# A change to a kernel

A Trainium2 kernel in raw Bass. Each change is traced through the code before it is run; then its result is given, and at the end why.

## The inputs

From the reference program:

~~~python
kernel_name = 'mk_lm_tower_d1_tok_ids512_r4_702f9e'
~~~

The reference program's inputs, by name, type and shape:

~~~text
x: int32 [4, 512]
fside_BS_event_times: float32 [4, 512]
mask_BS_i1_0: int32 [4, 512]
L0_tok_type_emb: float32 [32, 128]
L0_tok_Wq: float32 [4, 4, 128, 128]
L0_tok_bq: float32 [4, 4, 128]
L0_tok_Wk: float32 [4, 4, 128, 128]
L0_tok_bk: float32 [4, 4, 128]
L0_tok_Wv: float32 [4, 4, 128, 128]
L0_tok_bv: float32 [4, 4, 128]
L0_tok_Wo: float32 [4, 4, 128, 128]
L0_tok_bo: float32 [4, 4, 128]
L0_tok_ln_scale: float32 [4, 4, 128]
L0_tok_ln_bias: float32 [4, 4, 128]
L0_tok_final_scale: float32 [128]
L0_tok_final_bias: float32 [128]
L0_ffn_switch_w: float32 [16, 128]
L0_ffn_switch_b: float32 [16]
L0_ffn_expert_w: float32 [16, 128, 128]
L0_ffn_expert_b: float32 [16, 128]
~~~

## The kernel

This version passes the check below. Parts that the changes do not touch are left out, as marked.

~~~python
from contextlib import ExitStack
import numpy as np
import concourse.bass as bass
from concourse import mybir
F32 = mybir.dt.float32
F32R = mybir.dt.float32r
BF16 = mybir.dt.bfloat16
I32 = mybir.dt.int32
U32 = mybir.dt.uint32
ALU = mybir.AluOpType
ACT = mybir.ActivationFunctionType
AX = mybir.AxisListType
P = 128
B, S = 4, 512
NC = S // P
NT = B * NC
H, L, V, E = 4, 4, 32, 16
NG = H * L
NU = NG * B
CAP = int(1.2 * B * S / E)
EPS = 1e-5
NEG = -1e9
SCALE = 1.0 / np.sqrt(P)
BIG = 1.5 * 2.0 ** 23
TWO_PI = 2.0 * np.pi
PI1 = 6.28125
PI2 = float(np.float32(np.round((TWO_PI - PI1) * 2 ** 20) / 2 ** 20))
PI3 = float(TWO_PI - PI1 - PI2)
PI_MAX = 3.1415925
NORMS = [(0, "heads"), (0, "y"), (1, "heads"), (1, "y"), (2, "heads"), (2, "y"), (3, "heads"), (0, "x3"),
         (3, "y"), (1, "x3"), (2, "x3"), (3, "x3")]
TURNS = [(0, "y"), (1, "y"), (2, "y"), (0, "x3"), (3, "y"), (1, "x3"), (2, "x3"), (3, "x3")]
ROW_BQ, ROW_BK, ROW_BV, ROW_LNB, ROW_LNS, ROW_EB, ROW_SW, ROW_END = 0, 16, 32, 48, 64, 80, 96, 112
C_ID, C_IOTA, C_DIV, C_FOLD, C_TRI, C_END = 0, 128, 145, 209, 337, 465
def shape_constants():
    c = np.zeros((P, C_END), np.float32)
    c[:, C_ID:C_ID + P] = np.eye(P)
    fold = np.eye(P)
    fold[0, 1:] = -1.0
    fold[:, 0] = 0.0
    c[:, C_FOLD:C_FOLD + P] = fold
    c[:, C_TRI:C_TRI + P] = np.triu(np.ones((P, P)))
    rate = (2.0 * np.arange(P // 2)).astype(np.float32) * np.float32(-np.log(10000.0) / P)
    c[:, C_DIV:C_DIV + P // 2] = np.exp(rate)
    c[:, C_IOTA:C_IOTA + E] = np.arange(E)
    c[:, C_IOTA + E] = np.arange(P)
    return c
def tower(nc, ids, times, mask, type_emb, Wq, bq, Wk, bk, Wv, bv, Wo, bo, ln_scale, ln_bias,
          final_scale, final_bias, switch_w, switch_b, expert_w, expert_b, const, out):
    with ExitStack() as ctx:
        def sb(name, shape, dt=F32):
            return ctx.enter_context(nc.sbuf_tensor(name, shape, dt))
        def sem(name):
            return ctx.enter_context(nc.semaphore(name))
        bank = [ctx.enter_context(nc.psum_tensor(f"bank{i}", [P, 512], F32)) for i in range(8)]
        SC = bank[0:2]
        SA = bank[2:4]
        TB = bank[4]
        XB = bank[5]
        OB = [t[:, 0:258].rearrange("p (c d) -> p c d", c=2) for t in bank[6:8]]
        EMB = [bank[i] for i in (1, 2, 3, 7)]
        LOGIT = TB[:, 0:NC * E].rearrange("p (c e) -> p c e", e=E)
        CUM = TB[:, 0:NC * E].rearrange("p (c e) -> p c e", e=E)
        K = sb("K", [P, C_END])
        ident = K[:, C_ID:C_ID + P]
        negident = sb("negident", [P, P], BF16)
        tri = sb("tri", [P, P], BF16)
        ones = sb("ones", [P, P], BF16)
        rows = sb("rows", [ROW_END, P])
        time_rows = sb("time_rows", [NT, P])
        mask_rows = sb("mask_rows", [NT, P])
        time_cols = sb("time_cols", [P, NT])
        mask_cols = sb("mask_cols", [P, NT])
        cols = sb("cols", [P, ROW_END])
        mask_i = sb("mask_i", [NT, P], I32)
        mask_b = sb("mask_b", [P, B * S], I32)
        key_mask = sb("key_mask", [P, B, S])
        masked_all = sb("masked_all", [P, B])
        some_key = sb("some_key", [P, B])
        key_bias = sb("key_bias", [P, NT])
        fin_s = sb("fin_s", [P, P])
        fin_b = sb("fin_b", [P, P])
        sw_b = sb("sw_b", [P, 1])
        half = sb("half", [P, NC])
        eps_in = sb("eps_in", [P, NC])
        eps_sum = sb("eps_sum", [P, NC])
        ids_b = sb("ids_b", [V, B * S], I32)
# ... lines 88 to 91 left out
        X = sb("X", [P, H, B, S])
        w_raw = sb("w_raw", [P, 4, P])
        bo_row = sb("bo_row", [1, P])
        fold_t = sb("fold_t", [P, P])
        lncol = sb("lncol", [P, 2])
        bias3 = sb("bias3", [P, 3])
        w_til = sb("w_til", [P, 3, P])
        g_hi = sb("g_hi", [P, P], F32R)
        g_lo = sb("g_lo", [P, P], F32R)
        wvo = sb("wvo", [P, P])
        stats = sb("stats", [P, NC, 6])
        mv = [sb(f"mv{i}", [P, NC, 2]) for i in range(2)]
# ... lines 104 to 145 left out
        onehot_ready, emb_ready, angle_ready, wave_ready = map(sem, "onehot_ready emb_ready angle_ready wave_ready".split())
        x_ready, key_mask_ready, some_ready, mask_ready, setup = map(
            sem, "x_ready key_mask_ready some_ready mask_ready setup".split())
        x_copied = [sem(f"x_copied{b}") for b in range(B)]
        lncol_ready, fold_ready, w1_ready, w1_copied = map(sem, "lncol_ready fold_ready w1_ready w1_copied".split())
        bias3_ready, w_til_ready, w2_ready, w2_copied, w_ready = map(
            sem, "bias3_ready w_til_ready w2_ready w2_copied w_ready".split())
        stats_ready, mv_ready, veps_ready, rstd_ready, z_ready = map(
            sem, "stats_ready mv_ready veps_ready rstd_ready z_ready".split())
# ... lines 155 to 169 left out
        def unit(g, j, ahead):
            gg, b = g + (j + ahead) // B, (j + ahead) % B
            if isinstance(gg, int) and not 0 <= gg < NG:
                return None
            return gg, b, gg * B + b
        def next_pair(g):
            return None if isinstance(g, int) and g + 1 >= NG else g + 1
        def last_pair(g):
            return isinstance(g, int) and g == NG - 1
        def at_least(eng, s, n):
            if not isinstance(n, int) or n > 0:
                eng.wait_ge(s, n)
        def apart(eng, s, n):
            at_least(eng, s, n)
            if not isinstance(n, int):
                eng.sem_inc(passed, 1)
        def run_steps(step):
            def run(eng):
                for g in (-1, 0):
                    for j in range(B):
                        step(g, j)
                with eng.Fori(1, NG - 1) as g:
                    for j in range(B):
                        step(g, j)
                for j in range(B):
                    step(NG - 1, j)
                step(NG, 0)
            return run
        block = ctx.enter_context(nc.Block())
        @block.sync
        def _(sp):
# ... lines 201 to 208 left out
            def step(g, j):
                gw = next_pair(g)
                if j == 0 and gw is not None:
                    at_least(sp, w_ready, gw)
                    i = (gw % H) * L + gw // H
                    for k, w in enumerate((Wq, Wk, Wv, Wo)):
                        v = w.rearrange("h l a b -> (h l) a b")
                        sp.dma_start(w_raw[:, k, :], v[bass.ds(i, 1), :, :].rearrange("o a b -> a (o b)")).then_inc(ld_w, 16)
                    sp.dma_start(bo_row[:, :], bo.rearrange("h l d -> (h l) d")[bass.ds(i, 1), :]).then_inc(ld_w, 16)
                if isinstance(g, int) and g == -1 and j == 0:
                    sp.dma_start(ew[:, :, :], expert_w.rearrange("e f d -> f e d")).then_inc(ld_tail, 16)
                    sp.dma_start(fin_s[:, :], final_scale.unsqueeze(0).to_broadcast([P, P])).then_inc(ld_tail, 16)
                    sp.dma_start(fin_b[:, :], final_bias.unsqueeze(0).to_broadcast([P, P])).then_inc(ld_tail, 16)
                if isinstance(g, int) and (g, j) in ((-1, 1), (-1, 2), (-1, 3), (0, 0)):
                    b = g * B + j + 3
                    sp.wait_ge(x_ready, b + 1)
                    sp.dma_start(X[:, 1:H, b, :], X[:, 0:1, b, :].to_broadcast([P, H - 1, S])).then_inc(x_copied[b], 16)
            run_steps(step)(sp)
            for j in range(NT):
                sp.wait_ge(acc_ready, j + 1)
                sp.dma_start(out.rearrange("b (c p) d -> (b c) p d", p=P)[j], acc_out[j % 2][:, :]).then_inc(stored[j % 2], 16)
            for s in stored:
                sp.wait_ge(s, 16 * NT // 2)
        @block.tensor
        def _(pe):
            pe.wait_ge(ld_times, 32)
            pe.wait_ge(ld_const, 16)
            pe.transpose(bank[0][:, 0:NT], time_rows[:, :], K[0:NT, C_ID:C_ID + NT])
            pe.wait_ge(mask_rows_ready, 1)
            pe.transpose(bank[0][:, NT:2 * NT], mask_rows[:, :], K[0:NT, C_ID:C_ID + NT]).then_inc(times_turned, 1)
            pe.wait_ge(rows_ready, 1)
            pe.transpose(TB[:, 0:ROW_END], rows[:, :], K[0:ROW_END, C_ID:C_ID + ROW_END]).then_inc(cols_turned, 1)
            pe.wait_ge(onehot_ready, 1)
            for b in range(B):
                for c in range(NC):
                    mm = pe.matmul(EMB[b][:, c * P:(c + 1) * P],
                                   onehot[:, (b * NC + c) * P:(b * NC + c + 1) * P], emb[:, :],
                                   start=True, stop=True)
                mm.then_inc(emb_ready, 1)
            def scores(u, kc):
                g, b, n = u
                at_least(pe, exp_done, NC * n + kc - 1)
                if kc == 0:
                    at_least(pe, tl_ready, n + 1)
                    if isinstance(g, int) and n == 0:
                        pe.wait_ge(x_ready, B)
                ks = slice(kc * P, (kc + 1) * P)
                o = SC[kc % 2][:, :]
                pe.matmul(o, zh[b][:, ks], th[b % 2][:, :], start=True, stop=False)
                pe.matmul(o, zh[b][:, ks], tl[b % 2][:, :], start=False, stop=False)
                pe.matmul(o, zl[b][:, ks], th[b % 2][:, :], start=False, stop=True).then_inc(sc_ready, 1)
            def times_values(u, kc):
                g, b, n = u
                at_least(pe, exp_done, NC * n + kc + 1)
                if kc == 0:
                    at_least(pe, x_updated, n)
                for c in range(NC):
                    mm = pe.matmul(OB[c // 2][:, c % 2, :], prob[kc][:, c * P:(c + 1) * P],
                                   val[b][:, kc, :], start=(kc == 0 and c % 2 == 0), stop=(kc == NC - 1),
                                   skip_group_check=True)
                mm.then_inc(av_done, 1)
            def rough_scores(u, c):
                g, b, n = u
                if c == 0:
                    at_least(pe, th_ready, n + 1)
                    if isinstance(g, int) and n == 0:
                        pe.wait_ge(x_ready, 3)
                at_least(pe, max_ready, NC * n + c - 1)
                pe.matmul(SA[c % 2][:, :], th[b % 2][:, c * P:(c + 1) * P], zh[b][:, :],
                          start=True, stop=True).then_inc(sa_ready, 1)
            def turn_z(u):
                g, b, n = u
                at_least(pe, z_ready, n + 1)
                at_least(pe, v_copied, n)
                for c in range(NC):
                    mm = pe.transpose(XB[:, c * P:(c + 1) * P], z[b % 2][:, c, :], ident)
                mm.then_inc(zt_ready, 1)
            def values(u):
                g, b, n = u
                at_least(pe, zt_copied, n + 1)
                at_least(pe, w_ready, g + 1)
                for c in range(NC):
                    mm = pe.matmul(XB[:, c * P:(c + 1) * P], zT[b][:, c * P:(c + 1) * P], wvo[:, :],
                                   start=True, stop=True)
                mm.then_inc(v_ready, 1)
            def project(u):
                g, b, n = u
                at_least(pe, zlo_ready, n + 1)
                at_least(pe, tl_ready, n)
                pe.matmul(TB[:, :], g_hi[:, :], zh[b][:, :], start=True, stop=False)
                pe.matmul(TB[:, :], g_hi[:, :], zl[b][:, :], start=False, stop=False)
                pe.matmul(TB[:, :], g_lo[:, :], zh[b][:, :], start=False, stop=True).then_inc(t_ready, 1)
            def inject(u):
                g, b, n = u
                at_least(pe, max_ready, NC * (n + 1))
                for c in range(NC):
                    mm = pe.matmul(TB[0:1, c * P:(c + 1) * P], mcol[:, c:c + 1], negident[:, :],
                                   start=False, stop=True, skip_group_check=True)
                mm.then_inc(inj_ready, 1)
            def fold_1(gw, n2):
                at_least(pe, fold_ready, gw + 1)
                at_least(pe, ld_w, 80 * (gw + 1))
                if n2:
                    at_least(pe, zt_copied, n2[2] + 1)
                for k in range(3):
                    mm = pe.matmul(XB[:, k * P:(k + 1) * P], w_raw[:, k, :], fold_t[:, :], start=True, stop=True)
                mm.then_inc(w1_ready, 1)
            def fold_2(gw):
                at_least(pe, w_til_ready, gw + 1)
                at_least(pe, v_copied, gw * B - 1)
                pe.matmul(XB[:, 0:P], w_til[:, 0, :], w_til[:, 1, :], start=True, stop=True)
                pe.matmul(XB[:, P:2 * P], w_til[:, 2, :], w_raw[:, 3, :], start=True, stop=True).then_inc(w2_ready, 1)
            def turn_experts(q):
                pe.wait_ge(ew_folded, 4)
                if q:
                    pe.wait_ge(ew_ready, q)
                for k in range(4):
                    mm = pe.transpose(XB[:, k * P:(k + 1) * P], ew[:, 4 * q + k, :], ident)
                mm.then_inc(ew_turned, 1)
            def step(g, j):
                last, now, nxt, nxt2 = (unit(g, j, a) for a in (-1, 0, 1, 2))
                gw = next_pair(g)
                if now: scores(now, 0)
                if j == 2 and gw is not None: fold_2(gw)
                if last: times_values(last, 2)
                if nxt: rough_scores(nxt, 0)
                if j == 2 and gw is not None:
                    at_least(pe, w_ready, gw + 1)
                if last_pair(g) and j >= 2: turn_experts(2 * j - 4)
                if nxt2: turn_z(nxt2)
                if nxt: rough_scores(nxt, 1)
                if last: times_values(last, 3)
                if now: scores(now, 1)
                if nxt: rough_scores(nxt, 2)
                if j == 1 and gw is not None:
                    at_least(pe, v_copied, gw * B - 1)
                    fold_1(gw, nxt2)
                if nxt: rough_scores(nxt, 3)
                if now: scores(now, 2)
                if nxt2:
                    if j == 1 and gw is not None:
                        at_least(pe, w1_copied, g + 2)
                    values(nxt2)
                if last_pair(g) and j >= 2: turn_experts(2 * j - 3)
                if nxt: inject(nxt)
                if now: times_values(now, 0)
                if now: scores(now, 3)
                if now: times_values(now, 1)
                if nxt2: project(nxt2)
            run_steps(step)(pe)
            def turn_rows(b, what):
                i = TURNS.index((b, what))
                if i == 0:
                    pe.wait_ge(ew_ready, 4)
                pe.wait_ge(*((y_ready, b + 1) if what == "y" else (x3_ready, b + 1)))
                if i:
                    pe.wait_ge(turned_copied, i)
                for c in range(NC):
                    mm = pe.transpose(XB[:, c * P:(c + 1) * P], val[b][:, c, 0:P] if what == "y" else x3[:, b * NC + c, :], ident)
                mm.then_inc(turned, 1)
            def tail_values(b, kc):
                pe.wait_ge(tail_exp, NC * b + kc + 1)
                if kc == 0:
                    pe.wait_ge(*((h1_ready, b) if b else (x_updated, NU)))
                for c in range(NC):
                    mm = pe.matmul(OB[c // 2][:, c % 2, :], prob[kc][:, c * P:(c + 1) * P], val[b][:, kc, :],
                                   start=(kc == 0 and c % 2 == 0), stop=(kc == NC - 1), skip_group_check=True)
                mm.then_inc(tail_av, 1)
            def tail_scores(b, kc):
                if kc == 0:
                    pe.wait_ge(turned_copied, TURNS.index((b, "y")) + 1)
                if NC * b + kc >= 2:
                    pe.wait_ge(tail_exp, NC * b + kc - 1)
                pe.matmul(SC[kc % 2][:, :], ones[:, :], square[:, b, :, :], start=True, stop=False)
                pe.matmul(SC[kc % 2][:, :], zT[b][:, kc * P:(kc + 1) * P], zT[b][:, :],
                          start=False, stop=True).then_inc(tail_sc, 1)
            def attend(b):
                tail_scores(b, 0)
                tail_scores(b, 1)
                if b == 2: logits(0)
                tail_values(b, 0)
                tail_scores(b, 2)
                tail_values(b, 1)
                tail_scores(b, 3)
                if b < B - 1: turn_rows(b + 1, "y")
                if b == 3: logits(1)
                tail_values(b, 2)
                tail_values(b, 3)
            def logits(b):
                pe.wait_ge(turned_copied, TURNS.index((b, "x3")) + 1)
                if b:
                    pe.wait_ge(group_ready, b)
                for c in range(NC):
                    mm = pe.matmul(LOGIT[:, c, :], zT[b][:, c * P:(c + 1) * P], cols[:, ROW_SW:ROW_SW + E],
                                   start=True, stop=True)
                mm.then_inc(logit_ready, 1)
            def count_routes(b):
                pe.wait_ge(routed, b + 1)
                pe.matmul(CUM, tri[:, :], route1[:, b * NC:(b + 1) * NC, :], start=True, stop=True)
                for i in range((b + 1) * NC - 1):
                    c = max(i + 1 - b * NC, 0)
                    mm = pe.matmul(CUM[:, c:NC, :], ones[:, :], route1[:, i:i + 1, :].to_broadcast([P, NC - c, E]),
                                   start=False, stop=True, skip_group_check=True)
                mm.then_inc(cum_ready, 1)
            def turn_groups(j):
                if j < NT:
                    pe.wait_ge(xg_ready, j + 1)
                    if j >= 2:
                        pe.wait_ge(grouped_ready, j - 1)
                    for a in range(4):
                        mm = pe.transpose(SA[j % 2][:, a * P:(a + 1) * P], xg[j % 2][:, a, :], ident)
                    mm.then_inc(grouped, 1)
# ... lines 421 to 453 left out
        @block.scalar
        def _(act):
            act.dma_start(K[:, :], const).then_inc(ld_const, 16)
            act.dma_start(ids_b[:, :], ids.rearrange("b s -> (b s)").unsqueeze(0).to_broadcast([V, B * S])).then_inc(ld_ids, 16)
            act.dma_start(emb[:, :], type_emb).then_inc(ld_ids, 16)
            act.wait_ge(times_turned, 1)
            act.copy(time_cols[:, :], bank[0][:, 0:NT])
            act.copy(mask_cols[:, :], bank[0][:, NT:2 * NT]).then_inc(times_ready, 1)
            act.wait_ge(cols_turned, 1)
            act.copy(cols[:, 0:ROW_EB].rearrange("p (k l h) -> p k h l", l=L, h=H),
                     TB[:, 0:ROW_EB].rearrange("p (k h l) -> p k h l", l=L, h=H))
            act.copy(cols[:, ROW_EB:ROW_END], TB[:, ROW_EB:ROW_END]).then_inc(cols_ready, 1)
            def waves(b):
                act.wait_ge(angle_ready, b // 2 + 1)
                w = wave[:, b, :].rearrange("p (c i a) -> p c i a", c=NC, a=2)
                act.activation(w[:, :, :, 0], angle[:, b * NC:(b + 1) * NC, :], ACT.Sin)
                act.activation(w[:, :, :, 1], turns[:, b * NC:(b + 1) * NC, :], ACT.Sin, scale=-1.0, bias=half_pi[:, 0:1]).then_inc(wave_ready, 1)
            def exps(u, kc):
                g, b, n = u
                at_least(act, sc_ready, NC * n + kc + 1)
                at_least(act, av_done, NC * (n - 1) + kc + 1)
                act.activation(prob[kc][:, :], SC[kc % 2][:, :], ACT.Exp,
                               bias=key_bias[:, b * NC + kc:b * NC + kc + 1]).then_inc(exp_done, 1)
            def step(g, j):
                now, nxt, nxt2 = (unit(g, j, a) for a in (0, 1, 2))
                gw = next_pair(g)
                if isinstance(g, int) and g == -1 and j in (0, 2):
                    waves(j)
                    waves(j + 1)
                if isinstance(g, int) and (g, j) == (0, 0):
                    act.wait_ge(mask_ready, 1)
                if now: exps(now, 0)
                if j == 2 and gw is not None:
                    at_least(act, w2_ready, gw + 1)
                    act.activation(g_hi[:, :], XB[:, 0:P], ACT.Identity, scale=float(SCALE)).then_inc(w2_copied, 1)
                    act.copy(wvo[:, :], XB[:, P:2 * P]).then_inc(w2_copied, 1)
                if last_pair(g) and j >= 2: experts_high(2 * j - 4)
                if nxt2:
                    at_least(act, zt_ready, nxt2[2] + 1)
                    act.copy(zh[nxt2[1]][:, :], XB[:, :]).then_inc(zhi_ready, 1)
                    act.copy(zT[nxt2[1]][:, :], XB[:, :]).then_inc(zt_copied, 1)
                if now: exps(now, 1)
                if j == 1 and gw is not None:
                    at_least(act, w1_ready, gw + 1)
                    act.copy(w_til[:, :, :], XB[:, 0:3 * P].rearrange("p (k d) -> p k d", k=3)).then_inc(w1_copied, 1)
                if now: exps(now, 2)
                if last_pair(g) and j >= 2: experts_high(2 * j - 3)
                if nxt2:
                    at_least(act, v_ready, nxt2[2] + 1)
                    act.copy(val[nxt2[1]][:, :, 0:P], XB[:, :].rearrange("p (c d) -> p c d", c=NC)).then_inc(v_copied, 1)
                if nxt:
                    at_least(act, inj_ready, nxt[2] + 1)
                    act.activation(th[nxt[1] % 2][0:1, :], TB[0:1, :], ACT.Identity,
                                   scale=some_key[0:1, nxt[1]:nxt[1] + 1]).then_inc(row_ready, 1)
                if now: exps(now, 3)
                if nxt2:
                    if isinstance(g, int) and nxt2[2] == 0:
                        act.wait_ge(some_ready, 1)
                    at_least(act, t_ready, nxt2[2] + 1)
                    act.activation(th[nxt2[1] % 2][:, :], TB[:, :], ACT.Identity,
                                   scale=some_key[:, nxt2[1]:nxt2[1] + 1]).then_inc(th_ready, 1)
            def experts_high(q):
                act.wait_ge(ew_turned, q + 1)
                act.copy(eh[:, 4 * q:4 * q + 4, :], XB[:, :].rearrange("p (k d) -> p k d", k=4)).then_inc(ew_high, 1)
            run_steps(step)(act)
            def turned_copy(b, i):
                act.wait_ge(turned, i + 1)
                act.copy(zT[b][:, :], XB[:, :]).then_inc(turned_copied, 1)
            def attention_exps(b):
                for kc in range(NC):
                    act.wait_ge(tail_sc, NC * b + kc + 1)
                    if b:
                        act.wait_ge(tail_av, NC * (b - 1) + kc + 1)
                    act.activation(prob[kc][:, :], SC[kc % 2][:, :], ACT.Exp).then_inc(tail_exp, 1)
                    if kc == 2 and b < B - 1:
                        turned_copy(b + 1, TURNS.index((b + 1, "y")))
            def route_exps(b):
                js = slice(b * NC, (b + 1) * NC)
                act.wait_ge(lshift_ready, b + 1)
                act.activation(lexp[:, js, :], lexp[:, js, :], ACT.Exp).then_inc(lexp_ready, 1)
            def group_rows(j):
                if j < NT:
                    act.wait_ge(group_ready, j // NC + 1)
                    for a in range(4):
                        ins = act.activation(xg[j % 2][:, a, :], x3[:, j, :], ACT.Identity, scale=group[:, j, a:a + 1])
                    ins.then_inc(xg_ready, 1)
# ... lines 540 to 561 left out
        def _(dve):
            count = [0]
            def then(ins):
                count[0] += 1
                ins.then_inc(chain, 1)
                dve.wait_ge(chain, count[0])
            for t in z + [x3]:
                dve.memset(t[:, :, 0:1], 1.0)
            for t in val:
                dve.memset(t[:, :, P:P + 1], 1.0)
            dve.memset(half_pi[:, :], float(np.pi / 2))
            dve.memset(half[:, :], -0.5)
            dve.memset(eps_in[:, :], EPS)
            dve.memset(eps_sum[:, :], H * H * EPS)
            dve.memset(ones[:, :], 1.0)
            dve.wait_ge(ld_times, 32)
            dve.tensor_scalar(mask_rows[:, :], mask_i[:, :], 0, NEG, ALU.is_equal, ALU.mult).then_inc(mask_rows_ready, 1)
            dve.wait_ge(ld_rows, 16 * 8)
            sw_rows = rows[ROW_SW:ROW_SW + E, :]
            then(dve.tensor_scalar(sw_rows[:, 1:P], sw_rows[:, 1:P], sw_rows[:, 0:1], None, ALU.subtract))
            dve.tensor_copy(sw_rows[:, 0:1], sw_b[ROW_SW:ROW_SW + E, :]).then_inc(rows_ready, 1)
            dve.wait_ge(ld_const, 16)
            dve.wait_ge(ld_ids, 32)
            dve.tensor_scalar(onehot[:, :], ids_b[:, :], K[0:V, C_IOTA + E:C_IOTA + E + 1], None,
                              ALU.is_equal).then_inc(onehot_ready, 1)
            dve.tensor_copy(tri[:, :], K[:, C_TRI:C_TRI + P])
            dve.tensor_scalar(negident[:, :], ident, -1.0, None, ALU.mult).then_inc(setup, 1)
            def encode(b):
                js = slice(b * NC, (b + 2) * NC)
                n = 2 * NC
                a, k = angle[:, js, :], turns[:, js, :]
                then(dve.tensor_tensor(a, time_cols[:, js].unsqueeze(2).to_broadcast([P, n, P // 2]),
                                       K[:, C_DIV:C_DIV + P // 2].unsqueeze(1).to_broadcast([P, n, P // 2]), ALU.mult))
                then(dve.tensor_scalar(k, a, float(1.0 / TWO_PI), BIG, ALU.mult, ALU.add))
                then(dve.tensor_scalar(k, k, BIG, None, ALU.subtract))
                for part in (PI1, PI2, PI3):
                    then(dve.scalar_tensor_tensor(out=a, in0=k, scalar=-part, in1=a, op0=ALU.mult, op1=ALU.add))
                then(dve.tensor_scalar(a, a, PI_MAX, -PI_MAX, ALU.min, ALU.max))
                dve.scalar_tensor_tensor(out=k, in0=a, scalar=-1.0, in1=a, op0=ALU.mult, op1=ALU.max).then_inc(angle_ready, 1)
            def masks():
                dve.wait_ge(key_mask_ready, 1)
                then(dve.tensor_reduce(masked_all[:, :], key_mask[:, :, :], AX.X, ALU.max))
                dve.tensor_scalar(some_key[:, :], masked_all[:, :], 0.0, None, ALU.is_equal).then_inc(some_ready, 1)
                dve.wait_ge(some_ready, 1)
                for b in range(B):
                    dve.tensor_scalar(key_mask[:, b, :], key_mask[:, b, :], some_key[:, b:b + 1], None, ALU.mult)
                dve.tensor_tensor(key_bias[:, :].rearrange("p (b c) -> p b c", b=B),
                                  mask_cols[:, :].rearrange("p (b c) -> p b c", b=B),
                                  some_key[:, :].unsqueeze(2).to_broadcast([P, B, NC]), ALU.mult).then_inc(mask_ready, 1)
            dve.wait_ge(times_ready, 1)
            encode(0)
            def maxima(u, c):
                g, b, n = u
                if c == 0:
                    apart(dve, inj_ready, n)
                apart(dve, sa_ready, NC * n + c + 1)
                sa = SA[c % 2][:, :]
                dve.tensor_tensor_reduce(out=sa, in0=sa, in1=key_mask[:, b, :], scale=1.0, scalar=-3e38,
                                         op0=ALU.add, op1=ALU.max, accum_out=mcol[:, c:c + 1]).then_inc(max_ready, 1)
            def row_stats(x, n, i):
                for c in range(NC):
                    ins = dve.bn_stats(stats[:, c, :], x[:, c * P:(c + 1) * P])
                ins.then_inc(stats_ready, 1)
                apart(dve, rstd_ready, n - 1)
                apart(dve, stats_ready, n + 1)
                for c in range(NC):
                    ins = dve.bn_aggr(mv[i][:, c, :], stats[:, c, :])
                ins.then_inc(mv_ready, 1)
            def step(g, j):
                last, now, nxt, nxt2, nxt3 = (unit(g, j, a) for a in (-1, 0, 1, 2, 3))
                gw = next_pair(g)
                if nxt3 and nxt3[2] is not None and isinstance(nxt3[0], int) and nxt3[0] == 0:
                    b = nxt3[1]
                    dve.wait_ge(wave_ready, b + 1)
                    dve.wait_ge(emb_ready, b + 1)
                    dve.tensor_tensor(X[:, 0, b, :], wave[:, b, :], EMB[b][:, :], ALU.add).then_inc(x_ready, 1)
                    dve.wait_ge(x_ready, b + 1)
                if isinstance(g, int) and g == 0 and j:
                    dve.wait_ge(x_copied[j - 1], 16)
                    if j == 3:
                        dve.wait_ge(x_copied[3], 16)
                if isinstance(g, int) and (g, j) == (-1, 3):
                    dve.wait_ge(mask_ready, 1)
                if j == 2 and gw is not None:
                    at_least(dve, w2_copied, 2 * (gw + 1))
                    dve.scalar_tensor_tensor(out=g_lo[:, :], in0=XB[:, 0:P], scalar=float(SCALE), in1=g_hi[:, :].bitcast(F32),
                                             op0=ALU.mult, op1=ALU.subtract)
                    dve.tensor_tensor(wvo[0:1, :], wvo[0:1, :], bo_row[:, :], ALU.add).then_inc(w_ready, 1)
                if nxt: maxima(nxt, 0)
                if last_pair(g) and j >= 2: experts_low(2 * j - 4)
                if nxt: maxima(nxt, 1)
                if last:
                    g_, b_, n_ = last
                    at_least(dve, av_done, NC * (n_ + 1))
                    dve.reciprocal(rsum[:, 0:2], OB[0][:, :, P])
                    dve.reciprocal(rsum[:, 2:4], OB[1][:, :, P]).then_inc(rsum_ready, 1)
                    at_least(dve, rsum_ready, n_ + 1)
                    if last_pair(g_):
                        dve.wait_ge(summed, (H - 1) * (b_ + 1))
                    for c in range(NC):
                        xs = h0[:, b_, c * P:(c + 1) * P] if last_pair(g_) else X[:, g_ % H, b_, c * P:(c + 1) * P]
                        ins = dve.scalar_tensor_tensor(out=xs, in0=OB[c // 2][:, c % 2, 0:P], scalar=rsum[:, c:c + 1],
                                                       in1=xs, op0=ALU.mult, op1=ALU.add)
                    ins.then_inc(x_updated, 1)
                if nxt: maxima(nxt, 2)
                if nxt: maxima(nxt, 3)
                if last_pair(g) and j >= 2: experts_low(2 * j - 3)
                if nxt2:
                    at_least(dve, zt_copied, nxt2[2] + 1)
                    dve.tensor_tensor(zl[nxt2[1]][:, :], zT[nxt2[1]][:, :], zh[nxt2[1]][:, :].bitcast(F32),
                                      ALU.subtract).then_inc(zlo_ready, 1)
                if nxt3:
                    row_stats(X[:, nxt3[0] % H, nxt3[1], :], nxt3[2], nxt3[1] % 2)
                if nxt:
                    at_least(dve, row_ready, nxt[2] + 1)
                    t = nxt[1] % 2
                    dve.scalar_tensor_tensor(out=tl[t][:, :], in0=TB[:, :], scalar=some_key[:, nxt[1]:nxt[1] + 1],
                                             in1=th[t][:, :].bitcast(F32), op0=ALU.mult, op1=ALU.subtract).then_inc(tl_ready, 1)
                if nxt3:
                    at_least(dve, rstd_ready, nxt3[2] + 1)
                    at_least(dve, zt_ready, nxt3[2] - 1)
                    for c in range(NC):
                        ins = dve.tensor_scalar(z[nxt3[1] % 2][:, c, 1:P], X[:, nxt3[0] % H, nxt3[1], c * P + 1:(c + 1) * P],
                                                mv[nxt3[1] % 2][:, c, 0:1], rstd[nxt3[1] % 2][:, c:c + 1],
                                                ALU.subtract, ALU.mult)
                    ins.then_inc(z_ready, 1)
                if isinstance(g, int) and (g, j) == (-1, 1):
                    encode(2)
                    masks()
                if last_pair(g) and j == 1:
                    heads_norm(0)
                if last_pair(g) and j == 2:
                    encoder_output(0)
                    attention_input(0)
                if last_pair(g) and j == 3:
                    heads_norm(1)
                    encoder_output(1)
                    attention_input(1)
            def experts_low(q):
                dve.wait_ge(ew_high, q + 1)
                dve.tensor_tensor(el[:, 4 * q:4 * q + 4, :], XB[:, :].rearrange("p (k d) -> p k d", k=4),
                                  eh[:, 4 * q:4 * q + 4, :].bitcast(F32), ALU.subtract).then_inc(ew_ready, 1)
            def stats_of(b, what, x):
                i = NORMS.index((b, what))
                row_stats(x, NU + i, i % 2)
            def factors(b, what):
                i = NORMS.index((b, what))
                dve.wait_ge(rstd_ready, NU + i + 1)
                return mv[i % 2][:, :, 0], mv[i % 2][:, :, 1], rstd[i % 2]
            def normalised(out_, x, mean, factor, c):
                return dve.tensor_scalar(out_, x, mean[:, c:c + 1], factor[:, c:c + 1], ALU.subtract, ALU.mult)
            def heads_norm(b):
                dve.wait_ge(x_updated, NU - B + b + 1)
                stats_of(b, "heads", h0[:, b, :])
            def encoder_output(b):
                h3 = h0[:, b, :].rearrange("p (c d) -> p c d", c=NC)
                dve.wait_ge(ld_tail, 48)
                mean, _, factor = factors(b, "heads")
                for c in range(NC):
                    ins = normalised(h3[:, c, :], h3[:, c, :], mean, factor, c)
                then(ins)
                then(dve.tensor_tensor(h3, h3, fin_s[:, :].unsqueeze(1).to_broadcast([P, NC, P]), ALU.mult))
                then(dve.tensor_tensor(h3, h3, fin_b[:, :].unsqueeze(1).to_broadcast([P, NC, P]), ALU.add))
                stats_of(b, "y", h0[:, b, :])
            def attention_input(b):
                h3 = h0[:, b, :].rearrange("p (c d) -> p c d", c=NC)
                mean, variance, factor = factors(b, "y")
                then(dve.tensor_tensor(negsq[:, :], variance, factor[:, :], ALU.mult))
                then(dve.scalar_tensor_tensor(out=negsq[:, :], in0=negsq[:, :], scalar=-float(P), in1=factor[:, :],
                                              op0=ALU.mult, op1=ALU.mult))
                for c in range(NC):
                    normalised(val[b][:, c, 0:P], h3[:, c, :], mean, factor, c)
                dve.tensor_tensor(square[:, b, :, :], ident.unsqueeze(1).to_broadcast([P, NC, P]),
                                  negsq[:, :].unsqueeze(2).to_broadcast([P, NC, P]), ALU.mult).then_inc(y_ready, 1)
            run_steps(step)(dve)
            def attended(b):
                dve.wait_ge(tail_av, NC * (b + 1))
                dve.reciprocal(rsum[:, 0:2], OB[0][:, :, P])
                then(dve.reciprocal(rsum[:, 2:4], OB[1][:, :, P]))
                for c in range(NC):
                    ins = dve.scalar_tensor_tensor(out=h1[:, b * NC + c, :], in0=OB[c // 2][:, c % 2, 0:P], scalar=rsum[:, c:c + 1],
                                                   in1=h0[:, b, c * P:(c + 1) * P], op0=ALU.mult, op1=ALU.add)
                ins.then_inc(h1_ready, 1)
                dve.wait_ge(h1_ready, b + 1)
                stats_of(b, "x3", h1[:, b * NC:(b + 1) * NC, :].rearrange("p c d -> p (c d)"))
            def experts_input(b):
                js = slice(b * NC, (b + 1) * NC)
                mean, _, factor = factors(b, "x3")
                for c in range(NC):
                    j = b * NC + c
                    normalised(x3[:, j, 1:P], h1[:, j, 1:P], mean, factor, c)
                then(dve.tensor_tensor(x3_0[:, js], h1[:, js, 0], mean, ALU.subtract))
                dve.tensor_tensor(x3_0[:, js], x3_0[:, js], factor[:, :], ALU.mult).then_inc(x3_ready, 1)
            def route(b):
                js = slice(b * NC, (b + 1) * NC)
# ... lines 757 to 761 left out
                dve.tensor_tensor(lexp[:, js, :], logit[:, js, :], top8[:, js, 0:1].to_broadcast([P, NC, E]),
                                  ALU.subtract).then_inc(lshift_ready, 1)
                for c in range(NC):
                    ins = dve.max_index(idx8[:, b * NC + c, :], top8[:, b * NC + c, :], logit[:, b * NC + c, :])
# ... lines 766 to 768 left out
            def choose(b):
                js = slice(b * NC, (b + 1) * NC)
                dve.wait_ge(lexp_ready, b + 1)
                dve.tensor_reduce(lsum[:, js], lexp[:, js, :], AX.X, ALU.add)
                dve.wait_ge(cum_ready, b + 1)
                then(dve.scalar_tensor_tensor(out=gate[:, js, :], in0=CUM, scalar=float(CAP) + 0.5, in1=route1[:, js, :],
                                              op0=ALU.is_le, op1=ALU.mult))
                dve.tensor_reduce(group[:, js, :], gate[:, js, :].rearrange("p c (a i) -> p c a i", i=4), AX.X,
                                  ALU.add).then_inc(group_ready, 1)
                dve.tensor_reduce(member[:, js, :], gate[:, js, :].rearrange("p c (a i) -> p c i a", i=4), AX.X, ALU.add)
                then(dve.reciprocal(rprob[:, js], lsum[:, js]))
                dve.wait_ge(group_ready, b + 1)
                dve.tensor_reduce(drop[:, js], group[:, js, :], AX.X, ALU.add)
                then(dve.tensor_tensor(member[:, js, :], member[:, js, :], rprob[:, js].unsqueeze(2).to_broadcast([P, NC, 4]),
                                       ALU.mult))
                then(dve.tensor_scalar(drop[:, js], drop[:, js], -1.0, 1.0, ALU.mult, ALU.add))
                then(dve.tensor_tensor(drop[:, js], drop[:, js], rprob[:, js], ALU.mult))
                then(dve.scalar_tensor_tensor(out=x3_0[:, js], in0=x3_0[:, js], scalar=-1.0, in1=drop[:, js],
                                              op0=ALU.add, op1=ALU.mult))
                then(dve.tensor_tensor(h1[:, js, 0], h1[:, js, 0], x3_0[:, js], ALU.add))
            def grouped_low(j):
                dve.wait_ge(grouped_high, j + 1)
                dve.tensor_tensor(tl[j % 2][:, :], SA[j % 2][:, :], th[j % 2][:, :].bitcast(F32),
                                  ALU.subtract).then_inc(grouped_ready, 1)
            def add_experts(j):
                a = acc[j % 2][:, :]
                then(dve.scalar_tensor_tensor(out=a, in0=x3[:, j, :], scalar=drop[:, j:j + 1], in1=h1[:, j, :],
                                              op0=ALU.mult, op1=ALU.add))
                dve.wait_ge(expert_out, j + 1)
                if j >= 2:
                    dve.wait_ge(stored[j % 2], 16 * (j // 2))
                for i in range(4):
                    ins = dve.scalar_tensor_tensor(out=a if i < 3 else acc_out[j % 2][:, :], in0=SC[j % 2][:, i * P:(i + 1) * P],
                                                   scalar=member[:, j, i:i + 1], in1=a, op0=ALU.mult, op1=ALU.add)
                    if i < 3:
                        then(ins)
# ... lines 805 to 832 left out
        def _(pool):
            def fold_matrix(gw):
                pool.tensor_copy(lncol[:, 0:1], cols[:, bass.ds(ROW_LNS + gw, 1)])
                pool.tensor_copy(lncol[:, 1:2], cols[:, bass.ds(ROW_LNB + gw, 1)]).then_inc(lncol_ready, 1)
                apart(pool, w1_ready, gw)
                apart(pool, lncol_ready, gw + 1)
                pool.tensor_scalar(fold_t[:, 1:P], K[:, C_FOLD + 1:C_FOLD + P], lncol[:, 0:1], None, ALU.mult)
                pool.tensor_copy(fold_t[:, 0:1], lncol[:, 1:2]).then_inc(fold_ready, 1)
            def normaliser(n, i, eps):
                at_least(pool, mv_ready, n + 1)
                pool.tensor_tensor(veps[i][:, :], mv[i][:, :, 1], eps[:, :], ALU.add).then_inc(veps_ready, 1)
                at_least(pool, veps_ready, n + 1)
                at_least(pool, z_ready, n - 1)
                pool.tensor_tensor(rstd[i][:, :], veps[i][:, :], half[:, :], ALU.pow).then_inc(rstd_ready, 1)
            def head_sums(b):
                pool.wait_ge(x_updated, (NG - 2) * B + b + 1)
                for h in range(1, H):
                    pool.tensor_tensor(h0[:, b, :], X[:, 0, b, :] if h == 1 else h0[:, b, :], X[:, h, b, :],
                                       ALU.add).then_inc(summed, 1)
                    if h < H - 1:
                        pool.wait_ge(summed, (H - 1) * b + h)
            def step(g, j):
                now, nxt2, nxt3 = (unit(g, j, a) for a in (0, 2, 3))
                gw = next_pair(g)
                if j == 0 and gw is not None:
                    fold_matrix(gw)
                if j == 1 and gw is not None:
                    pool.tensor_copy(bias3[:, :], cols[:, 0:3 * NG].rearrange("p (k g) -> p g k", k=3)[:, bass.ds(gw, 1), :]
                                     .rearrange("p o k -> p (o k)")).then_inc(bias3_ready, 1)
                    at_least(pool, bias3_ready, gw + 1)
                    at_least(pool, w1_copied, gw + 1)
                    pool.tensor_tensor(w_til[:, :, 0], w_til[:, :, 0], bias3[:, :], ALU.add).then_inc(w_til_ready, 1)
                if last_pair(g):
                    head_sums(j)
                if nxt3:
                    normaliser(nxt3[2], nxt3[1] % 2, eps_in)
                if isinstance(g, int) and g == 0:
                    q = slice(4 * j, 4 * j + 4)
                    if j == 0:
                        pool.wait_ge(ld_tail, 48)
                    pool.tensor_tensor(ew[:, q, 1:P], ew[:, q, 1:P], ew[:, q, 0:1].to_broadcast([P, 4, P - 1]),
                                       ALU.subtract).then_inc(ew_sub, 1)
                    pool.wait_ge(ew_sub, j + 1)
                    pool.tensor_copy(ew[:, q, 0], cols[:, ROW_EB + 4 * j:ROW_EB + 4 * j + 4]).then_inc(ew_folded, 1)
            pool.wait_ge(ld_mask, 16)
            pool.tensor_scalar(key_mask[:, :, :].rearrange("p b s -> p (b s)"), mask_b[:, :], 0, NEG,
                               ALU.is_equal, ALU.mult).then_inc(key_mask_ready, 1)
            pool.wait_ge(setup, 1)
            pool.wait_ge(cols_ready, 1)
            run_steps(step)(pool)
            for n, (b, what) in enumerate(NORMS, NU):
                pool.wait_ge(mv_ready, n + 1)
                pool.tensor_tensor(veps[n % 2][:, :], mv[n % 2][:, :, 1], (eps_sum if what == "heads" else eps_in)[:, :],
                                   ALU.add).then_inc(veps_ready, 1)
                pool.wait_ge(veps_ready, n + 1)
                pool.tensor_tensor(rstd[n % 2][:, :], veps[n % 2][:, :], half[:, :], ALU.pow).then_inc(rstd_ready, 1)
_INS = ["x", "fside_BS_event_times", "mask_BS_i1_0", "L0_tok_type_emb", "L0_tok_Wq", "L0_tok_bq", "L0_tok_Wk",
# ... lines 890 to 892 left out
def kernel(**inputs):
# ... lines 894 to 897 left out
    for name in _INS:
        a = np.ascontiguousarray(inputs[name])
        arrays[f"in_{name}"] = a
        args.append(nc.dram_tensor(f"in_{name}", a.shape, mybir.dt.from_np(a.dtype), kind="ExternalInput").ap())
    const = shape_constants()
    arrays["in_const"] = const
    args.append(nc.dram_tensor("in_const", const.shape, F32, kind="ExternalInput").ap())
    args.append(nc.dram_tensor("out_h", (B, S, P), F32, kind="ExternalOutput").ap())
# ... lines 906 to 909 left out
~~~

## The check

Each version is built for the chip and then run in the instruction-level simulator with its race detector on. The run must end, and the outputs must be finite and agree with the reference within bounds. A version can fail by a data race, a semaphore race, a deadlock, NaN or inf, wrong values, a read of memory that it has not written, or a refusal by the build. The simulator fills memory that was never written with NaN and refuses most reads of bytes that still belong to an earlier tile.

## Change 1, to the kernel above

~~~diff
--- before.py
+++ after.py
@@ -477,9 +477,9 @@
             def step(g, j):
                 now, nxt, nxt2 = (unit(g, j, a) for a in (0, 1, 2))
                 gw = next_pair(g)
-                if isinstance(g, int) and g == -1 and j in (0, 2):
-                    waves(j)
-                    waves(j + 1)
+                if isinstance(g, int) and (g, j) == (-1, 0):
+                    waves(0)
+                    waves(1)
                 if isinstance(g, int) and (g, j) == (0, 0):
                     act.wait_ge(mask_ready, 1)
                 if now: exps(now, 0)
@@ -506,6 +506,9 @@
                     act.activation(th[nxt[1] % 2][0:1, :], TB[0:1, :], ACT.Identity,
                                    scale=some_key[0:1, nxt[1]:nxt[1] + 1]).then_inc(row_ready, 1)
                 if now: exps(now, 3)
+                if isinstance(g, int) and (g, j) == (-1, 3):
+                    waves(2)
+                    waves(3)
                 if nxt2:
                     if isinstance(g, int) and nxt2[2] == 0:
                         act.wait_ge(some_ready, 1)
@@ -598,10 +601,11 @@
                     then(dve.scalar_tensor_tensor(out=a, in0=k, scalar=-part, in1=a, op0=ALU.mult, op1=ALU.add))
                 then(dve.tensor_scalar(a, a, PI_MAX, -PI_MAX, ALU.min, ALU.max))
                 dve.scalar_tensor_tensor(out=k, in0=a, scalar=-1.0, in1=a, op0=ALU.mult, op1=ALU.max).then_inc(angle_ready, 1)
-            def masks():
+            def some_keys():
                 dve.wait_ge(key_mask_ready, 1)
                 then(dve.tensor_reduce(masked_all[:, :], key_mask[:, :, :], AX.X, ALU.max))
                 dve.tensor_scalar(some_key[:, :], masked_all[:, :], 0.0, None, ALU.is_equal).then_inc(some_ready, 1)
+            def masks():
                 dve.wait_ge(some_ready, 1)
                 for b in range(B):
                     dve.tensor_scalar(key_mask[:, b, :], key_mask[:, b, :], some_key[:, b:b + 1], None, ALU.mult)
@@ -630,6 +634,11 @@
             def step(g, j):
                 last, now, nxt, nxt2, nxt3 = (unit(g, j, a) for a in (-1, 0, 1, 2, 3))
                 gw = next_pair(g)
+                if j == 2 and gw is not None:
+                    at_least(dve, w2_copied, 2 * (gw + 1))
+                    dve.scalar_tensor_tensor(out=g_lo[:, :], in0=XB[:, 0:P], scalar=float(SCALE), in1=g_hi[:, :].bitcast(F32),
+                                             op0=ALU.mult, op1=ALU.subtract)
+                    dve.tensor_tensor(wvo[0:1, :], wvo[0:1, :], bo_row[:, :], ALU.add).then_inc(w_ready, 1)
                 if nxt3 and nxt3[2] is not None and isinstance(nxt3[0], int) and nxt3[0] == 0:
                     b = nxt3[1]
                     dve.wait_ge(wave_ready, b + 1)
@@ -642,11 +651,6 @@
                         dve.wait_ge(x_copied[3], 16)
                 if isinstance(g, int) and (g, j) == (-1, 3):
                     dve.wait_ge(mask_ready, 1)
-                if j == 2 and gw is not None:
-                    at_least(dve, w2_copied, 2 * (gw + 1))
-                    dve.scalar_tensor_tensor(out=g_lo[:, :], in0=XB[:, 0:P], scalar=float(SCALE), in1=g_hi[:, :].bitcast(F32),
-                                             op0=ALU.mult, op1=ALU.subtract)
-                    dve.tensor_tensor(wvo[0:1, :], wvo[0:1, :], bo_row[:, :], ALU.add).then_inc(w_ready, 1)
                 if nxt: maxima(nxt, 0)
                 if last_pair(g) and j >= 2: experts_low(2 * j - 4)
                 if nxt: maxima(nxt, 1)
@@ -672,6 +676,8 @@
                                       ALU.subtract).then_inc(zlo_ready, 1)
                 if nxt3:
                     row_stats(X[:, nxt3[0] % H, nxt3[1], :], nxt3[2], nxt3[1] % 2)
+                if isinstance(g, int) and (g, j) == (-1, 1):
+                    some_keys()
                 if nxt:
                     at_least(dve, row_ready, nxt[2] + 1)
                     t = nxt[1] % 2
@@ -685,7 +691,7 @@
                                                 mv[nxt3[1] % 2][:, c, 0:1], rstd[nxt3[1] % 2][:, c:c + 1],
                                                 ALU.subtract, ALU.mult)
                     ins.then_inc(z_ready, 1)
-                if isinstance(g, int) and (g, j) == (-1, 1):
+                if isinstance(g, int) and (g, j) == (-1, 2):
                     encode(2)
                     masks()
                 if last_pair(g) and j == 1:
~~~

### Trace

1. The hunks in order:
 - ACT start of `step`: `waves(0)`, `waves(1)` stay at (-1,0), and `waves(2)`, `waves(3)` leave (-1,2). Touches `wave`, `angle`, `turns`, `wave_ready`.
 - ACT after `if now: exps(now, 3)`: `waves(2)`, `waves(3)` arrive at (-1,3).
 - DVE `masks()` is split, and `some_keys()` takes the reduction and `some_key`, with `some_ready`.
 - DVE `g_lo`/`wvo` block (XB, `w2_copied`, `w_ready`) moves to the top of `step`, above the X add and the `x_copied` and `mask_ready` waits.
 - DVE calls `some_keys()` at (-1,1) after `row_stats`.
 - DVE `encode(2)` and `masks()` move from (-1,1) to the end of (-1,2).

2. Unit numbers for the first trips, with n = 4g + j + ahead and None below 0. At (-1,1) only nxt3 = 0 exists. At (-1,2) nxt2 = 0 and nxt3 = 1. At (-1,3) nxt = 0, nxt2 = 1 and nxt3 = 2. At (0,0) now = 0, nxt = 1, nxt2 = 2, nxt3 = 3.

3. Do `waves(0)` and `waves(1)` still serve the early X adds? `act.wait_ge(angle_ready, b // 2 + 1)` needs 1, which `encode(0)` gives before the DVE steps. `wave_ready` reaches 2. The DVE at (-1,1) needs `wave_ready` 1 and at (-1,2) needs 2; both are met.

4. Is the moved `g_lo` block reachable at (-1,2)? It waits `w2_copied` 2. ACT gives these after `w2_ready` 1 from `fold_2(0)`, which needs `w_til_ready` 1. Pool gives that at (-1,1) after `w1_copied` 1, from ACT after `fold_1`. At (-1,1) nxt2 is None, so `fold_1` waits only `fold_ready` 1 and `ld_w` 80. None of this needs the DVE X add of (-1,2). Its operands and their producers are unchanged, and for a middle g the blocks it passed are all inactive, since they hold for the first steps only. The move closes on those conditions.

5. Does `some_key` exist before its readers? Its writer now runs at (-1,1) after `key_mask_ready`, with `then` between the reduction and the comparison. ACT waits `some_ready` 1 at (-1,2) before scaling `th` for n = 0. `masks()` at (-1,2) waits the same semaphore before it scales `key_mask`. Thus `th_ready` 1 can be reached at (-1,2).

6. Does `encode(2)` reach ACT? It stands at the end of (-1,2) on the DVE, before `masks()`, and gives `angle_ready` 2. The preceding waits there are `zt_copied` 1, `rstd_ready` 2 and the X wait, and the normaliser and `turn_z(0)` supply them. So `angle_ready` 2 and `mask_ready` 1 arrive before the DVE enters (-1,3). It writes `angle` and `turns` rows 8 to 15, disjoint from rows 0 to 7 that the first waves read.

7. Who gives `wave_ready` 3 when the DVE enters (-1,3)? nxt3 is (0, 2, 2), so `dve.wait_ge(wave_ready, b + 1)` waits for 3 before anything else of that step. The count stands at 2. Only `waves(2)` adds the third increment, and ACT issues it late in its own (-1,3).

8. What does ACT have to pass first in (-1,3)? In order: `at_least(act, zt_ready, nxt2[2] + 1)` with value 2; then `v_ready` 2; then `at_least(act, inj_ready, nxt[2] + 1)` with value 1; only then `waves(2)`.

9. Can PE give `zt_ready` 2? In PE's (-1,3), `rough_scores(nxt, 0)` comes before `turn_z(nxt2)`. For n = 0 and c = 0 it takes `pe.wait_ge(x_ready, 3)`. `x_ready` is 2 after the adds for b = 0 and 1; the third comes from the DVE X add for b = 2, which stands behind `wave_ready` 3. PE therefore stops before `turn_z(1)`.

10. Does another path break the ring? `zt_ready` is incremented by `turn_z` alone, once at (-1,2), so it is 1. A second ring also exists: `inject(0)` needs `max_ready` 4, whose increments come from `maxima(0, c)` on the DVE in (-1,3), after the same `wave_ready` wait. Even without the `x_ready` wait, ACT would stay at `inj_ready` 1. In the old placement ACT issued `waves(2)` at the head of (-1,2), ahead of these waits.

11. Is something else wrong before the ring? The partly left-out lines of kernel and the Pool block do not appear to increment these semaphores inside the printed `step` functions; the printed producers are the only ones considered. `EMB[2]` (bank 3) and `EMB[1]` (bank 2) are read by the X adds before `rough_scores` may write them, by the same `x_ready` 3 wait. No race is seen ahead of the stop.

12. The ring is DVE on `wave_ready` 3, ACT on `zt_ready` 2 and PE on `x_ready` 3. It depends on no timing and lies at the third prologue step, so every schedule meets it. The forecast is a deadlock at (-1,3), before any output is stored.

Verdict before the run: it deadlocks (chance of passing: 2 in 100).

### Result

The version deadlocked.

~~~text
DeadlockException: Deadlock detected!
simulate(): machine quiescent with 17 timeline(s) still parked — deadlock:
  core 0 I-1754: parked on SemWait { wait: SyncWait { sync_type: semaphore, id: 142, ant_name: Some("zt_ready"), wait_mode: sem_ge_imm, wait_value: Some(2), wait_reg: None }, receive_overhead_ns: 8 }
  core 0 I-202: parked on SemWait { wait: SyncWait { sync_type: semaphore, id: 119, ant_name: Some("x_ready"), wait_mode: sem_ge_imm, wait_value: Some(3), wait_reg: None }, receive_overhead_ns: 29 }
[cut]
~~~

## Trying a fix

Steps 7 to 10 found this ring: the message parks on `zt_ready` 2, ACT's wait, and `x_ready` 3, PE's; the rest is cut. A repair must issue `waves(2)` before ACT's `zt_ready` wait, so the head of (-1, 3) serves and keeps the delay.

~~~diff
--- before.py
+++ after.py
@@ -481,4 +481,7 @@
                     waves(0)
                     waves(1)
+                if isinstance(g, int) and (g, j) == (-1, 3):
+                    waves(2)
+                    waves(3)
                 if isinstance(g, int) and (g, j) == (0, 0):
                     act.wait_ge(mask_ready, 1)
@@ -507,7 +510,4 @@
                                    scale=some_key[0:1, nxt[1]:nxt[1] + 1]).then_inc(row_ready, 1)
                 if now: exps(now, 3)
-                if isinstance(g, int) and (g, j) == (-1, 3):
-                    waves(2)
-                    waves(3)
                 if nxt2:
                     if isinstance(g, int) and nxt2[2] == 0:
~~~

At the head of (-1, 3) the waves need only `angle_ready` 2, which the DVE gives at the end of (-1, 2) without anything from ACT's (-1, 3). `wave_ready` 3 then frees the X add, `x_ready` 3 and `turn_z(1)`. The counts stay the same, and `mask_ready` still precedes the first `maxima`. The remaining risk is that left-out declarations let `wave`, `angle` or `turns` share storage with something written in (-1, 2); that seems unlikely. Chance of passing: 88 in 100.

The patched version passed the check.

The pass confirms that issuing both waves at the head of (-1, 3) cures the deadlock; the patched version was not run on a chip. It gives up the later place behind `exps(now, 3)`. The end of ACT's (-1, 2) is the same place in ACT's issue order. "Must" holds only while the orders of PE and the DVE stay as they are: with `turn_z(nxt2)` ahead of `rough_scores(nxt, 0)` on PE, the waves could also stand between ACT's `zt_ready` and `v_ready` waits. "PE's" goes beyond the message, which names no engine: SP's (-1, 3) also waits for `x_ready` 3. The forecast guessed that left-out declarations share no storage; no fault was reported.

## Why change 1 failed

The rule comes from the code: each queue issues in order, so a producer must not stand behind a wait that needs its own increment. Before the change, `waves(2)` stood at the head of ACT's (-1, 2), and `encode(2)` and `masks()` ended the DVE's (-1, 1). A chip would hang too (not run); the Trainium skill's page "Debugging Trainium Hangs" lists an unsatisfiable set of semaphore waits as a cause.

The trace in hindsight. Steps 7 to 9 decided it.

Step 10 is false in "Even without the `x_ready` wait, ACT would stay at `inj_ready` 1": PE would stop at `rough_scores(nxt, 2)` on `max_ready` 1, before `values(nxt2)`, so ACT would stay at `v_ready` 2. The second ring is real but closes there; the patched version lacks it, as its waves precede these waits.

Step 6's list of the waits ahead of `encode(2)` in the DVE's (-1, 2) is incomplete: `w2_copied` 2, which step 4 follows, and `stats_ready` 2, which the DVE's own `bn_stats` gives, stand there too. Both are met, so its conclusion holds.

Step 12 is false in "the third prologue step": (-1, 3) is the fourth, after (-1, 0), (-1, 1) and (-1, 2).

Step 11 leaned on left-out lines. The patched version's pass shows no race or second fault in the parts of the change that it keeps.

To carry over. When a producer moves later in one engine's step, list every wait now ahead of it and follow each through the other engines' issue order, checking whether any of them needs an increment that the producer has still to give.
